# A change to a kernel

A Trainium2 kernel in Tile for eight cores. Each change is traced through the code before it is run; then its result is given, and at the end why.

## The inputs

From the reference program:

~~~python
kernel_name = 'mk_conv_preact_d2_conv_nchw512_e6a6fe'
~~~

The reference program's inputs, by name, type and shape, before any split over the cores:

~~~text
x: bfloat16 [16, 512, 64, 64]
L0_conv_K_w: bfloat16 [49, 512]
L0_conv_K_b: bfloat16 [49]
L0_conv_conv0_w: bfloat16 [512, 512]
L0_conv_conv0_b: bfloat16 [512]
L0_conv_ln_w: bfloat16 [512, 7, 7]
L0_conv_ln_b: bfloat16 [512, 7, 7]
L0_conv_conv1_w: bfloat16 [512, 512]
L0_conv_conv1_b: bfloat16 [512]
L1_conv_WA: bfloat16 [128, 512]
L1_conv_bA: bfloat16 [128]
L1_conv_WB: bfloat16 [128, 512]
L1_conv_bB: bfloat16 [128]
L1_conv_WV: bfloat16 [128, 512]
L1_conv_bV: bfloat16 [128]
L1_conv_WR: bfloat16 [512, 128]
L1_conv_bR: bfloat16 [512]
~~~

## The kernel

This version passes the check below.

~~~python
import numpy as np
from concourse import bass, mybir
from concourse.replica_groups import get_cc_xor_peer_info
F32 = mybir.dt.float32
BF = mybir.dt.bfloat16
ALU = mybir.AluOpType
ACTF = mybir.ActivationFunctionType
AX = mybir.AxisListType
N_CORES = 8
NB = 2
CB = 4
HW = 4096
KK = 49
def input_shard_spec():
    return {"x": (("core_a", "core_b", "hbm"), None, None, None)}
def bc(ap, *shape):
    return ap.to_broadcast(list(shape))
def kernel(tc, ins, outs):
    nc = tc.nc
    out = outs[0].rearrange("b (k p) h w -> b k p (h w)", p=128)
    xin = ins["x"].rearrange("b (k p) h w -> b k p (h w)", p=128)
    eye_np = np.eye(128, dtype=np.float32)
    grp_np = np.kron(np.eye(8), np.ones((16, 16))).astype(np.float32) / 16.0
    m8_np = np.tile(np.eye(8, dtype=np.float32), (16, 1))
    eye_d = nc.inline_tensor(eye_np, name="eyec")
    grp_d = nc.inline_tensor(grp_np, name="grpc")
    m8_d = nc.inline_tensor(m8_np, name="m8c")
    from contextlib import ExitStack
    with ExitStack() as es:
        cst = es.enter_context(tc.sbuf_pool(name="cst", bufs=1))
        big = es.enter_context(tc.sbuf_pool(name="big", bufs=1))
        wrk = es.enter_context(tc.sbuf_pool(name="wrk", bufs=2))
        ps = es.enter_context(tc.psum_pool(name="ps", bufs=1))
        dram = es.enter_context(tc.tile_pool(name="dram", bufs=1, space=bass.MemoryType.DRAM))
        es.enter_context(nc.allow_non_contiguous_dma(reason="small weight loads"))
        ND = 3
        land0 = dram.tile([7, ND, 128, HW // 2], BF, name="land0")
        groups = [list(range(8))]
        def collective(shared, n):
            return tc.collective(replica_groups=groups, shared_outs=shared, sems=n, alternate_barrier_sems=True)
        held = ExitStack()
        es.enter_context(held)
        cc_now = [held.enter_context(collective([land0[:]], ND))]
        def ptile(shape, dt, tag, bufs):
            return ps.tile(shape, dt, name=tag, tag=tag, bufs=bufs)
        eye = cst.tile([128, 128], BF, name="eye")
        eyef = cst.tile([128, 128], F32, name="eyef")
        grp = cst.tile([128, 128], F32, name="grp")
        m8 = cst.tile([128, 8], F32, name="m8")
        grpn = cst.tile([128, 128], F32, name="grpn")
        junk = cst.tile([128, 1024], BF, name="junk")
        zero = cst.tile([128, 1], BF, name="zero")
        nc.vector.memset(zero[:], 0.0)
        onesf = cst.tile([128, 128], F32, name="onesf")
        onesb = cst.tile([128, 128], BF, name="onesb")
        allf = cst.tile([128, 128], F32, name="allf")
        xs_t = [big.tile([128, CB, HW], BF, name=f"x{b}") for b in range(NB)]
        kw_nt = wrk.tile([KK, 512], BF, name="kw_nt", tag="xT", bufs=2)
        nc.sync.dma_start(out=eyef[:], in_=eye_d[:, :])
        nc.sync.dma_start(out=xs_t[0][:, 3, :], in_=xin[0, 3])
        nc.sync.dma_start(out=xs_t[0][:, 0, :], in_=xin[0, 0])
        nc.sync.dma_start(out=grp[:], in_=grp_d[:, :])
        nc.sync.dma_start(out=kw_nt[:], in_=ins["L0_conv_K_w"][:, :])
        nc.sync.dma_start(out=xs_t[0][:, 1, :], in_=xin[0, 1])
        nc.sync.dma_start(out=xs_t[0][:, 2, :], in_=xin[0, 2])
        st_a = big.tile([128, HW], BF, name="st_a", tag="cvn", bufs=2)
        st_b = big.tile([128, 8 * 7 * 64], BF, name="st_b", tag="D", bufs=2)
        kw_n = kw_nt[:]
        w_n = [st_a[:, 2048 * i:2048 * (i + 1)].rearrange("p (o c) -> p o c", c=512) for i in range(2)]
        wabv_n = st_b[:, 512:2048].rearrange("p (i c) -> p i c", c=512)
        wr_n = st_b[:, 2048:2560].rearrange("p (o c) -> p o c", c=128)
        nc.sync.dma_start(out=m8[:], in_=m8_d[:, :])
        for i, wn in enumerate(("L0_conv_conv0_w", "L0_conv_conv1_w")):
            nc.sync.dma_start(out=w_n[i], in_=ins[wn].rearrange("(o p) c -> p o c", p=128))
        def colvec(name):
            t = cst.tile([128, 4], BF, name=name + "_b")
            nc.sync.dma_start(out=t[:], in_=ins[name][:].rearrange("(k p) -> p k", p=128))
            f = cst.tile([128, 4], F32, name=name + "_f")
            nc.vector.tensor_copy(f[:], t[:])
            return f
        b0 = colvec("L0_conv_conv0_b")
        b1 = colvec("L0_conv_conv1_b")
        bR = colvec("L1_conv_bR")
        lnw = cst.tile([128, 4, KK], BF, name="lnw")
        lnb = cst.tile([128, 4, KK], BF, name="lnb")
        nc.sync.dma_start(out=lnw[:], in_=ins["L0_conv_ln_w"].rearrange("(k p) i j -> p k (i j)", p=128))
        nc.sync.dma_start(out=lnb[:], in_=ins["L0_conv_ln_b"].rearrange("(k p) i j -> p k (i j)", p=128))
        babv = cst.tile([1, 384], BF, name="babv")
        for i, n in enumerate(("L1_conv_bA", "L1_conv_bB", "L1_conv_bV")):
            nc.sync.dma_start(out=babv[:, i * 128:(i + 1) * 128], in_=ins[n][:].rearrange("(a m) -> a m", a=1))
        for i, wn in enumerate(("L1_conv_WA", "L1_conv_WB", "L1_conv_WV")):
            nc.sync.dma_start(out=wabv_n[:, i], in_=ins[wn][:, :])
        nc.sync.dma_start(out=wr_n, in_=ins["L1_conv_WR"].rearrange("(o p) c -> p o c", p=128))
        for k in range(CB):
            nc.sync.dma_start(out=xs_t[1][:, k, :], in_=xin[1, k])
        nc.vector.tensor_scalar(grpn[:], grp[:], 1.0 / HW, None, ALU.mult)
        nc.vector.tensor_copy(eye[:], eyef[:])
        nc.vector.memset(onesf[:], 1.0)
        epst = cst.tile([128, 1], F32, name="epst")
        nc.vector.memset(epst[:], 1e-5)
        nc.vector.memset(onesb[:], 1.0)
        nc.vector.memset(allf[:], 1.0 / 128.0)
        def transposed(nat, rows, cols, dst_slice):
            nblk = (cols + 127) // 128
            t = ptile([128, 4, 128], BF, "tp", 2)
            for j in range(nblk):
                nc.tensor.transpose(t[:, j, :rows], nat[:, j * 128:(j + 1) * 128], eye[:rows, :rows])
            nc.scalar.copy(dst_slice, t[:, :nblk, :rows])
        kwT = cst.tile([128, 4, KK], BF, name="kwT")
        w0T = cst.tile([128, 4, 512], BF, name="w0T")
        w1T = cst.tile([128, 4, 512], BF, name="w1T")
        wabvT = cst.tile([128, 4, 384], BF, name="wabvT")
        wrT = cst.tile([128, 512], BF, name="wrT")
        ET = mybir.EngineType
        es.enter_context(tc.manual_schedule(engines={ET.PE, ET.Activation, ET.DVE, ET.SP, ET.Pool}))
        transposed(kw_n, KK, 512, kwT[:])
        def conv_weights(i):
            for o in range(4):
                transposed(w_n[i][:, o], 128, 512, (w0T, w1T)[i][:, :, o * 128:(o + 1) * 128])
        def late_weights():
            for i in range(3):
                transposed(wabv_n[:, i], 128, 512, wabvT[:, :, i * 128:(i + 1) * 128])
            for o in range(4):
                transposed(wr_n[:, o], 128, 128, wrT[:, o * 128:(o + 1) * 128].rearrange("p (a f) -> p a f", a=1))
        def stats_mm(t2, n, gmat, tag="tp", bufs=2):
            pst = ptile([128, 2, n], F32, tag, bufs)
            nc.tensor.matmul(pst[:].rearrange("p a n -> p (a n)"), gmat, t2.rearrange("p a n -> p (a n)"), start=True, stop=True)
            return pst
        def stats_fin(*args):
            for _ in stats_steps(*args):
                pass
        def stats_steps(pst, n, m_out, r_out, tagp):
            nc.vector.tensor_copy(m_out, pst[:, 0])
            var = wrk.tile([128, n], F32, name=tagp + "var")
            nc.vector.tensor_tensor(var[:], m_out, m_out, ALU.mult)
            nc.vector.tensor_tensor(var[:], pst[:, 1], var[:], ALU.subtract)
            nc.vector.tensor_scalar(var[:], var[:], 0.0, 1e-5, ALU.max, ALU.add)
            yield 0.4
            I32 = mybir.dt.int32
            y = wrk.tile([128, n], F32, name=tagp + "y")
            w = wrk.tile([128, n], F32, name=tagp + "w")
            nc.vector.tensor_scalar(y[:].bitcast(I32), var[:].bitcast(I32), 1, None, ALU.arith_shift_right)
            nc.vector.tensor_scalar(y[:].bitcast(I32), y[:].bitcast(I32), -1, 0x5F3759DF, ALU.mult, ALU.add)
            nc.vector.tensor_scalar(var[:], var[:], -0.5, None, ALU.mult)
            for it in range(3):
                yield 0.3
                if n == 1:
                    nc.vector.scalar_tensor_tensor(w[:], y[:], var[:, 0:1], y[:], ALU.mult, ALU.mult)
                else:
                    nc.vector.tensor_tensor(w[:], y[:], y[:], ALU.mult)
                    nc.vector.tensor_tensor(w[:], w[:], var[:], ALU.mult)
                nc.vector.scalar_tensor_tensor(r_out if it == 2 else y[:], w[:], 1.5, y[:], ALU.add, ALU.mult)
        def moments(t2, j, mv):
            nc.vector.tensor_copy(t2[:, 0, j:j + 1], mv[:, 0:1])
            nc.vector.scalar_tensor_tensor(t2[:, 1, j:j + 1], mv[:, 0:1], mv[:, 0:1], mv[:, 1:2], ALU.mult, ALU.add)
        zrow = cst.tile([1, 98], BF, name="zrow")
        nc.vector.memset(zrow[:], 0.0)
        PW = 68
        NR = 9
        PL = NR * PW
        RUN = 8 * PW + 4
        def load(S, k):
            x, m4 = S["x"], S["m4"]
            xp = big.tile([128, 8, NR, PW], BF, name="xp", tag="xp", bufs=2)
            xr = x[:, k, :].rearrange("p (j e w) -> p e j w", e=8, w=64)
            nc.vector.tensor_copy(xp[:, 3:8, 0:8, 4:], xr[:, 0:5])
            nc.vector.tensor_copy(xp[:, 0:3, 1:9, 4:], xr[:, 5:8])
            mk = m4[:, k:k + 1]
            for dst in (xp[:, :, :, 0:4], xp[:, 0:3, 0, 4:], xp[:, 3:8, 8, 4:]):
                zb = bc(zero[:].rearrange("p (a b) -> p a b", a=1) if len(dst.shape) == 3
                        else zero[:].rearrange("p (a b c) -> p a b c", a=1, b=1), *dst.shape)
                nc.vector.tensor_scalar(dst, zb, mk, None, ALU.add)
            xpf = xp[:].rearrange("p a r w -> p (a r w)")
            xs = big.tile([128, 16 * RUN + 8], BF, name="xs", tag="xs", bufs=2)
            def parts(s0, s1):
                for s in range(s0, s1):
                    o0 = (s % 8) * PL + (s // 8) * PW
                    nc.sync.dma_start(out=xs[8 * s:8 * s + 8, :16 * RUN], in_=xpf[:, o0:o0 + RUN])
            return xs, parts
        def taps(S, k, hh):
            GS = S["GS"]
            D = big.tile([128, 8 * 7, 8, 8], BF, name="D", tag="D", bufs=2)
            src = GS[:112, (k * 16 + hh * 8) * 98:(k * 16 + hh * 8 + 8) * 98].rearrange("p (a t) -> p a t", t=14)[:, :, 0:8]
            for c in range(8):
                nc.vector.tensor_scalar(D[:112, :, c, :], src, m8[:112, c:c + 1], None, ALU.mult)
            return D
        def gn1(b, S):
            x = xs_t[b]
            S["t2"] = t2 = wrk.tile([128, 2, CB], F32, name="s1t2")
            if b == 0:
                sa = wrk.tile([128, 2, 6], F32, name="s1sa", bufs=1)
                for i in range(6):
                    k, c = (3, i * 1024) if i < 4 else (2, (i - 2) * 1024)
                    for t in range(2):
                        nc.scalar.activation(junk[:], x[:, k, c:c + 1024], (ACTF.Copy, ACTF.Square)[t],
                                             scale=(1.0 / HW, 1.0 / 64)[t], accum_out=sa[:, t, i:i + 1])
            for k in range(3 if b == 0 else CB):
                n = 4 if b == 0 and k == 2 else 8
                st = wrk.tile([128, 8, 6], F32, name="s1st")
                for j in range(n):
                    nc.vector.bn_stats(st[:, j, :], x[:, k, j * 512:(j + 1) * 512])
                    yield
                mv = wrk.tile([128, 2], F32, name="s1mv")
                nc.vector.bn_aggr(mv[:], st[:, :n].rearrange("p a b -> p (a b)"))
                moments(t2, k, mv)
            if b == 0:
                half = wrk.tile([128, 2], F32, name="s1half", bufs=1)
                nc.vector.tensor_reduce(t2[:, :, 3], sa[:, :, 0:4], AX.X, ALU.add)
                nc.vector.tensor_reduce(half[:], sa[:, :, 4:6], AX.X, ALU.add)
                nc.vector.scalar_tensor_tensor(t2[:, :, 2], t2[:, :, 2], 0.5, half[:], ALU.mult, ALU.add)
        def fill(g, n):
            for _ in range(n):
                next(g, None)
        def front(b, S, more=None):
            x = xs_t[b]
            S["x"] = x
            t2 = S["t2"]
            S["m4"] = m4 = wrk.tile([128, CB], F32, name="m4")
            r4 = wrk.tile([128, CB], F32, name="r4")
            kws = wrk.tile([128, CB, KK], BF, name="kws", bufs=1)
            gts = [dram.tile([8 * n * 98 + 98], BF, name=f"gtaps{n}", bufs=2) for n in (16, 48)]
            for n, gt in zip((16, 48), gts):
                nc.sync.dma_start(out=gt[8 * n * 98:].rearrange("(p f) -> p f", p=1), in_=zrow[:])
            G = wrk.tile([128, CB, 7, 14], BF, name="G", bufs=1)
            nc.vector.memset(G[:, :, :, 0:7], 0.0)
            xTs = {}
            def trans(jj, vec=False):
                tp = ptile([128, 2, 512], BF, ("tp", "cv")[b == 0 and jj % 2], 2)
                for j in range(2):
                    n0 = (jj * 2 + j) * 128
                    for k in range(CB):
                        nc.tensor.transpose(tp[:, j, k * 128:(k + 1) * 128], x[:, k, n0:n0 + 128], eye[:])
                if b == 0:
                    if jj % 8 == 0:
                        xTs["h"] = big.tile([128, 8, 2, 512], BF, name="xTw", tag="xs", bufs=2)
                    xT = xTs["h"][:, jj % 8]
                else:
                    xT = wrk.tile([128, 2, 512], BF, name="xT", tag="xT", bufs=2)[:]
                (nc.vector.tensor_copy if vec else nc.scalar.copy)(xT, tp[:])
                return xT
            if b == 0:
                xT_l = [trans(jj) for jj in range(4)]
            pst = stats_mm(t2[:], CB, grp[:], "lg", 3)
            yield 0.5
            stats_fin(pst, CB, m4[:], r4[:], "s1")
            for k in range(CB):
                nc.vector.tensor_scalar(kws[:, k, :], kwT[:, k, :], r4[:, k:k + 1], None, ALU.mult)
            yield 1
            if b == 0:
                xT_l += [trans(4, True), trans(5)]
            L = big.tile([128, 32, KK], F32, name="L", tag="xp", bufs=2)
            m1c = wrk.tile([128, CB, KK], F32, name="m1c", tag="fm", bufs=1)
            for jj in range(4):
                pk = ptile([128, 8, KK], F32, "lg", 3)
                for j in range(8):
                    n0 = (jj * 8 + j) * 128
                    for k in range(CB):
                        nc.tensor.matmul(pk[:, j, :], x[:, k, n0:n0 + 128], kws[:, k, :], start=k == 0, stop=k == 3)
                nc.vector.tensor_reduce(m1c[:, jj, :], pk[:].rearrange("p j k -> p k j"), AX.X, ALU.max)
                nc.scalar.copy(L[:, jj * 8:(jj + 1) * 8, :], pk[:])
                yield 0.75
            if b == 0:
                xT_l += [trans(jj) for jj in range(6, 8)]
            m1 = wrk.tile([128, KK], F32, name="m1", bufs=1)
            nc.vector.tensor_reduce(m1[:], m1c[:].rearrange("p j k -> p k j"), AX.X, ALU.max)
            yield 1.5
            pm = ptile([KK, 128], F32, "lg", 3)
            nc.tensor.transpose(pm[:], m1[:], eyef[:])
            m49 = wrk.tile([KK, 1], F32, name="m49")
            nc.vector.tensor_reduce(m49[:], pm[:], AX.X, ALU.max)
            dm = wrk.tile([KK, KK], F32, name="dm", bufs=1)
            nc.vector.tensor_scalar(dm[:], eyef[:KK, :KK], m49[:], None, ALU.mult)
            yield 1
            pb = ptile([128, KK], F32, "lg", 3)
            nc.tensor.matmul(pb[:], onesf[:KK, :], dm[:], start=True, stop=True)
            mb = wrk.tile([128, KK], F32, name="mb", bufs=1)
            nc.vector.tensor_copy(mb[:], pb[:])
            P = wrk.tile([128, 32, KK], BF, name="P", bufs=1)
            for jj in range(4):
                js = slice(jj * 8, jj * 8 + 8)
                nc.vector.tensor_tensor(L[:, js], L[:, js], bc(mb[:].rearrange("p (a k) -> p a k", a=1), 128, 8, KK), ALU.subtract)
                nc.scalar.activation(P[:, js], L[:, js], ACTF.Exp)
            yield 1.5
            if b == 0:
                xT_l += [trans(jj, jj % 2 == 0) for jj in range(8, 12)]
            else:
                yield None
            tagn = ("lg", 3) if b == 0 else ("cv", 2)
            acc = ptile([128, 5, KK], F32, *(("acc", 1) if b == 0 else tagn))
            xT_n = None if b == 0 else trans(0)
            for jj in range(16):
                xT = xT_l[jj] if b == 0 else xT_n
                if b == 1 and jj < 15:
                    xT_n = trans(jj + 1, jj % 2 == 1)
                if b == 0 and jj < 4:
                    xT_l.append(trans(12 + jj, jj % 2 == 0))
                if b == 0 and jj == 8:
                    conv_weights(0)
                    S["xs0"], parts = load(S, 0)
                    fill(more, 2)
                for j in range(2):
                    jt = jj * 2 + j
                    for k in range(CB):
                        nc.tensor.matmul(acc[:, k, :], xT[:, j, k * 128:(k + 1) * 128], P[:, jt, :],
                                         start=jt == 0 and k == 0, stop=jt == 31, skip_group_check=True)
                    nc.tensor.matmul(acc[:, 4, :], onesb[:], P[:, jt, :], start=False, stop=jt == 31,
                                     skip_group_check=True)
                yield 0.5
            rs = wrk.tile([128, KK], F32, name="rs", bufs=1)
            nc.vector.reciprocal(rs[:], acc[:, 4, :])
            fm = wrk.tile([128, CB, KK], F32, name="fm", tag="fm", bufs=1)
            nc.vector.tensor_tensor(fm[:], acc[:, :4, :], bc(rs[:].rearrange("p (a k) -> p a k", a=1), 128, CB, KK), ALU.mult)
            yield 0.4
            f = wrk.tile([128, CB, KK], BF, name="f", bufs=1)
            for k in range(CB):
                nc.vector.tensor_scalar(f[:, k, :], fm[:, k, :], m4[:, k:k + 1], r4[:, k:k + 1], ALU.subtract, ALU.mult)
            yield 0.4
            ph = ptile([128, CB, KK], F32, *tagn)
            for o in range(CB):
                for k in range(CB):
                    nc.tensor.matmul(ph[:, o, :], w0T[:, k, o * 128:(o + 1) * 128], f[:, k, :], start=k == 0, stop=k == 3)
            if b == 0:
                parts(0, 14)
            yield 0.4
            h = wrk.tile([128, CB, KK], F32, name="h", bufs=1)
            nc.vector.tensor_tensor(h[:], ph[:], bc(b0[:].rearrange("p (k a) -> p k a", a=1), 128, CB, KK), ALU.add)
            st = wrk.tile([128, 6], F32, name="lst")
            nc.vector.bn_stats(st[:], h[:].rearrange("p a b -> p (a b)"))
            mv = wrk.tile([128, 2], F32, name="lmv")
            nc.vector.bn_aggr(mv[:], st[:])
            t2 = wrk.tile([128, 2, 1], F32, name="lt2")
            moments(t2, 0, mv)
            yield 1
            g = wrk.tile([128, 1], F32, name="lgm")
            r = wrk.tile([128, 1], F32, name="lgr")
            pst = stats_mm(t2[:], 1, allf[:])
            if b == 0:
                conv_weights(1)
            if b == 1:
                S["xs0"], parts = load(S, 0)
                parts(0, 14)
                yield 0.4
            yield from stats_steps(pst, 1, g[:], r[:], "l")
            nc.vector.tensor_scalar(h[:], h[:], g[:, 0:1], r[:], ALU.subtract, ALU.mult)
            yield 0.3
            nc.vector.tensor_tensor(h[:], h[:], lnw[:], ALU.mult)
            nc.vector.tensor_tensor(h[:], h[:], lnb[:], ALU.add)
            hr = wrk.tile([128, CB, KK], BF, name="hr", bufs=1)
            yield 0.3
            nc.vector.tensor_scalar(hr[:], h[:], 0.0, None, ALU.max)
            yield 1
            pg = ptile([128, CB, KK], F32, *tagn)
            for o in range(CB):
                for k in range(CB):
                    nc.tensor.matmul(pg[:, o, :], w1T[:, k, o * 128:(o + 1) * 128], hr[:, k, :], start=k == 0, stop=k == 3)
            gf = wrk.tile([128, CB, KK], F32, name="gf", bufs=1)
            nc.vector.tensor_tensor(gf[:], pg[:], bc(b1[:].rearrange("p (k a) -> p k a", a=1), 128, CB, KK), ALU.add)
            for dy in range(7):
                nc.vector.tensor_tensor(G[:, :, :, 13 - dy], gf[:, :, 7 * dy:7 * dy + 7],
                                        bc(r4[:].rearrange("p (k a) -> p k a", a=1), 128, CB, 7), ALU.mult)
                if dy == 3:
                    yield 0.3
            gtv = [gt[:8 * n * 98].rearrange("(c k g t) -> c k g t", c=8, g=16, t=98) for n, gt in zip((16, 48), gts)]
            for k in range(CB):
                (nc.gpsimd if b == 0 and k else nc.sync).dma_start(
                    out=gtv[k > 0][:, max(k - 1, 0)], in_=G[:, k].rearrange("p w t -> p (w t)"))
            S["cy"] = cy = wrk.tile([128, CB], F32, name="cy")
            nc.vector.tensor_reduce(cy[:], G[:].rearrange("p k a w -> p k (a w)"), AX.X, ALU.add)
            nc.vector.scalar_tensor_tensor(cy[:], cy[:], -1.0, m4[:], ALU.mult, ALU.mult)
            if b == 0:
                fill(more, 8)
            yield 2
            S["GS"] = GS = big.tile([128, 64 * 98], BF, name="GS")
            for part, (n, gt) in enumerate(zip((16, 48), gts)):
                for s in range(14):
                    o0 = 13 - s
                    ((nc.sync, nc.gpsimd, nc.scalar)[s % (3 - part)] if b == 0 else nc.sync).dma_start(
                        out=GS[8 * s:8 * s + 8, (0, 1568)[part]:(1568, 6272)[part]],
                        in_=gt[o0:o0 + 8 * n * 98].rearrange("(c f) -> c f", c=8))
            if b == 0:
                late_weights()
            yield 1
        def gn2(S, k0, k1):
            n = k1 - k0
            if k0 == 0:
                S["ws"] = wrk.tile([128, CB, 384], BF, name="ws", bufs=1)
                S["nm"] = wrk.tile([128, CB], BF, name="nm")
            ws, nm = S["ws"], S["nm"]
            t2 = wrk.tile([128, 2, n], F32, name=f"s2t2{n}")
            nc.vector.tensor_reduce(t2[:, 0], S["ysum"][:, k0:k1], AX.X, ALU.add)
            nc.vector.tensor_reduce(t2[:, 1], S["yss"][:, k0:k1], AX.X, ALU.add)
            m = wrk.tile([128, n], F32, name=f"s2m{n}")
            r = wrk.tile([128, n], F32, name=f"s2r{n}")
            pst = stats_mm(t2[:], n, grpn[:])
            stats_fin(pst, n, m[:], r[:], f"s2{n}")
            for k in range(k0, k1):
                nc.vector.tensor_scalar(ws[:, k, :], wabvT[:, k, :], r[:, k - k0:k - k0 + 1], None, ALU.mult)
            nc.vector.tensor_scalar(nm[:, k0:k1], m[:], -1.0, None, ALU.mult)
        def finish_steps(S, k, cvn):
            x, cy, ysum, yss = S["x"], S["cy"], S["ysum"], S["yss"]
            xv = x[:, k, :].rearrange("p (r u w) -> p u r w", u=8, w=64)
            cv = cvn[:].rearrange("p (u r w) -> p u r w", u=8, w=64)
            def square(i):
                for u in (2 * i, 2 * i + 1):
                    nc.scalar.activation(junk[:, :512].rearrange("p (r w) -> p r w", w=64), xv[:, u], ACTF.Square, accum_out=yss[:, k, u:u + 1])
            for i in range(4):
                for u in (2 * i, 2 * i + 1):
                    nc.vector.scalar_tensor_tensor(xv[:, u], cv[:, u], cy[:, k:k + 1], xv[:, u], ALU.add, ALU.add,
                                                   accum_out=ysum[:, k, u:u + 1])
                if i:
                    square(i - 1)
                yield
            square(3)
            yield
            if k == 2:
                gn2(S, 0, 3)
        def conv(SS):
            items = [(S, k) for S in SS for k in range(CB)]
            xs_n = SS[0]["xs0"]
            Dn = taps(SS[0], 0, 0)
            fin = iter(())
            yield
            for it, (S, k) in enumerate(items):
                nxt = items[it + 1] if it + 1 < len(items) else None
                xs = xs_n
                cvn = big.tile([128, HW], BF, name="cvn", tag="cvn", bufs=2)
                for G2 in range(8):
                    if G2 % 4 == 0:
                        D = Dn
                    if G2 == 0:
                        Dn = taps(S, k, 1)
                    if G2 == 1 and nxt:
                        xs_n, parts = load(*nxt)
                    if G2 >= 2 and k > 0:
                        next(fin, None)
                    elif G2 in (2, 3):
                        fill(fin, 2 if G2 == 2 else 3)
                    if G2 == 6 and nxt:
                        Dn2 = taps(*nxt, 0)
                    pc = ptile([128, 512], F32, "cv", 2)
                    for w in range(7):
                        for t in range(2):
                            g = 2 * G2 + t
                            st = g * RUN + w + 1
                            nc.tensor.matmul(
                                pc[64 * t:64 * t + 64, :],
                                D[:112, (g % 8) * 7 + w].rearrange("p c u -> p (c u)"),
                                xs[:112, st:st + 8 * PW].rearrange("p (r w) -> p r w", w=PW)[:, :, :64],
                                start=w == 0, stop=w == 6, tile_position=(0, 64 * t), skip_group_check=True)
                    stg = wrk.tile([128, 512], BF, name="stg", bufs=3)
                    nc.scalar.copy(stg[:], pc[:])
                    if 1 <= G2 <= 3 and nxt:
                        parts(5 * G2 - 5, min(5 * G2, 14))
                    for t in range(2):
                        g = 2 * G2 + t
                        q = nc.gpsimd if S is SS0 else nc.scalar if t and G2 in (0, 7) else nc.sync
                        q.dma_start(out=cvn[g:128:16, :], in_=stg[64 * t:64 * t + 64, :])
                    if G2 == 7 and nxt:
                        Dn = Dn2
                    yield
                fin = finish_steps(S, k, cvn)
            SS[0]["conv_done"] = True
            for _ in fin:
                yield
        brow = cst.tile([128, 384], BF, name="brow")
        nc.vector.memset(brow[:], 0.0)
        def back(b, S):
            y, ws, nm = S["x"], S["ws"], S["nm"]
            pqs = {}
            def logits(step, k0, k1):
                if k0 == 0:
                    tag, n = ("cv", 2) if b == 1 and step % 5 >= 3 else ("lg", 3)
                    pqs[step] = ptile([128, 3, 128], F32, tag, n)
                pqf = pqs[step][:].rearrange("p a b -> p (a b)")
                for k in range(k0, k1):
                    nc.tensor.matmul(pqf, y[:, k, step * 128:(step + 1) * 128], ws[:, k, :], start=k == 0, stop=False)
            ahead = 5 if b == 1 else 3
            for step in range(ahead):
                logits(step, 0, 3)
            yield 0
            gn2(S, 3, 4)
            yield 1
            def bias_row():
                pbr = ptile([1, 384], F32, "tp", 2)
                for k in range(CB):
                    nc.tensor.matmul(pbr[:], nm[:, k:k + 1], ws[:, k, :], start=k == 0, stop=k == 3)
                nc.vector.tensor_tensor(brow[0:1, :], pbr[:], babv[:], ALU.add)
            yield 0.5
            V = big.tile([128, HW], BF, name="V", tag="xp", bufs=2)
            pgd = ptile([128, 128], F32, "acc", 1)
            st = {}
            vns = {}
            for step in range(35):
                if step < 32:
                    if step == 0:
                        bias_row()
                        for s in range(ahead):
                            logits(s, 3, 4)
                    elif step >= ahead:
                        logits(step, 0, 4)
                    pq = pqs.pop(step)
                    pqf = pq[:].rearrange("p a b -> p (a b)")
                    nc.tensor.matmul(pqf, onesb[:], brow[:], start=False, stop=True)
                    nmx = wrk.tile([128, 2], F32, name="nmx", bufs=4)
                    nc.vector.tensor_reduce(nmx[:], pq[:, 1:3, :], AX.X, ALU.max, negate=True)
                    eb = wrk.tile([128, 2, 128], BF, name="eb", bufs=3)
                    sm = wrk.tile([128, 2], F32, name="sm", bufs=4)
                    for t in range(2):
                        nc.scalar.activation(eb[:, t, :], pq[:, 1 + t, :], ACTF.Exp, bias=nmx[:, t:t + 1],
                                             accum_out=sm[:, t:t + 1])
                    st[step] = (pq, eb, sm)
                if 1 <= step <= 32:
                    pq, eb, sm = st[step - 1]
                    j = step - 1
                    if j % 4 == 0:
                        vns[j // 4] = wrk.tile([128, 4, 128], BF, name="vn")
                    rsm = wrk.tile([128, 2], F32, name="rsm", bufs=4)
                    nc.vector.reciprocal(rsm[:], sm[:])
                    a = wrk.tile([128, 128], BF, name="a", bufs=4)
                    if j % 2:
                        nc.scalar.activation(a[:], pq[:, 0, :], ACTF.Copy, scale=rsm[:, 0:1])
                    else:
                        nc.vector.tensor_scalar(a[:], pq[:, 0, :], rsm[:, 0:1], None, ALU.mult)
                    nc.vector.tensor_scalar(vns[j // 4][:, j % 4, :], eb[:, 1, :], rsm[:, 1:2], None, ALU.mult)
                    st[j] = (a, eb)
                if step >= 3:
                    j = step - 3
                    a, eb = st.pop(j)
                    nc.tensor.matmul(pgd[:], a[:], eb[:, 0, :], start=j == 0, stop=j == 31)
                    if j % 4 == 3:
                        tv = ptile([128, 4, 128], BF, "tp", 2)
                        vn = vns.pop(j // 4)
                        for i in range(4):
                            nc.tensor.transpose(tv[:, i, :], vn[:, i, :], eye[:])
                        nc.scalar.copy(V[:, (j // 4) * 512:(j // 4 + 1) * 512], tv[:].rearrange("p a b -> p (a b)"))
                yield 0.12
            gd = wrk.tile([128, 128], BF, name="gd", bufs=1)
            nc.vector.tensor_copy(gd[:], pgd[:])
            pm = ptile([128, 512], F32, "lg", 3)
            nc.tensor.matmul(pm[:], gd[:], wrT[:], start=True, stop=True)
            m2T = wrk.tile([128, 512], BF, name="m2T", bufs=1)
            nc.vector.tensor_copy(m2T[:], pm[:])
            for k in range(CB):
                for j in range(8):
                    tag, n = ("cv", 2) if b == 1 and j % 5 >= 3 else ("lg", 3)
                    po = ptile([128, 512], F32, tag, n)
                    sl = y[:, k, j * 512:(j + 1) * 512]
                    on_act = j % 2 == 1
                    nc.tensor.matmul(po[:], m2T[:, k * 128:(k + 1) * 128], V[:, j * 512:(j + 1) * 512], start=True, stop=not on_act)
                    if on_act:
                        nc.tensor.matmul(po[:], eye[:], sl, start=False, stop=True)
                        nc.scalar.activation(sl, po[:], ACTF.Identity, bias=bR[:, k:k + 1])
                    else:
                        nc.vector.scalar_tensor_tensor(sl, po[:], bR[:, k:k + 1], sl, ALU.add, ALU.add)
                    if b == 1 and j % 2 == 1:
                        ship1(4 * k + j // 2, y)
                    if b == 0 and j % 4 == 3:
                        ship0(2 * k + j // 4, y, y[:, k, piece(j // 4)[1]])
                    yield 0.12
        H2 = HW // 2
        CUTS = ((0, 48), (48, 96), (96, 128))
        def piece(i):
            return i // 2, slice((i % 2) * H2, (i % 2 + 1) * H2)
        def increments(arm, senders=range(1, 8)):
            return sum(bin(get_cc_xor_peer_info(arm.logical + q, q).peer_dma_mask).count("1") for q in senders)
        def send(arm, cc, slot, dst, src):
            pi = get_cc_xor_peer_info(arm.logical, arm.logical % 8)
            cc.remote_dma(dst, src, remote_sem=slot, pid=pi.peer_pid,
                          routing_id=pi.peer_routing_id, dma_engine_mask=pi.peer_dma_mask)
        def in_dram(i):
            return lambda r: land0[r - 1, i]
        def in_x0(r):
            return xs_t[0][:, (r - 1) // 2, ((r - 1) % 2) * H2:((r - 1) % 2 + 1) * H2]
        def arms():
            return tc.SwitchCoreId([mybir.EngineType.Pool], n=128)
        def own(b, i, y):
            k, cols = piece(i)
            nc.gpsimd.dma_start(out=out[b, k][:, cols], in_=y[:, k, cols])
        def ship0(i, y, src):
            cc = cc_now[0]
            for arm in arms():
                r = arm.logical % 8
                if r == 0:
                    own(0, i, y)
                    if i == 0:
                        cc.wait_entry_barrier(synchronizes=[])
                    if i < ND:
                        cc.wait_inc(cc.sems[i], increments(arm), acquire=[in_dram(i)(q) for q in range(1, 8)])
                elif i < ND:
                    send(arm, cc, cc.sems[i], in_dram(i)(r), src)
        def open_again(arm, cc, i):
            for q in range(1, 8):
                pi = get_cc_xor_peer_info(arm.logical, q)
                cc.remote_sem_update(cc.sems[6 + i % 3], pid=pi.peer_pid, routing_id=pi.peer_routing_id,
                                     dma_engine_mask=pi.peer_dma_mask & -pi.peer_dma_mask, release=[place1[i](q)],
                                     local_sem=cc.sems[11])
        def ship1(u, y):
            cc = cc_now[0]
            i, h = u // 2, u % 2
            k, cols = u // 4, slice(u % 4 * 1024, u % 4 * 1024 + 1024)
            arrived = cc.sems[u % 6]
            def at(r):
                return place1[i](r)[:, h * 1024:h * 1024 + 1024]
            for arm in arms():
                r = arm.logical % 8
                if r == 0:
                    if u == 0:
                        open_again(arm, cc, 2)
                    cc.wait_inc(arrived, increments(arm), acquire=[at(q) for q in range(1, 8)])
                    for q in range(1, 8):
                        nc.gpsimd.dma_start(out=out[2 * q + 1, k][:, cols], in_=at(q))
                        if q == 1 and h == 1 and 1 <= i <= 5:
                            open_again(arm, cc, i + 2)
                    if u >= 8:
                        own(1, u - 8, y)
                    if u == 15:
                        cc.wait_inc(cc.sems[11], 42, block_collective=True)
                else:
                    if i >= 2 and h == 0:
                        cc.wait_inc(cc.sems[6 + i % 3], 1, block_collective=True)
                    send(arm, cc, arrived, at(r), y[:, k, cols])
        every = range(1, 8)
        def quarter(j):
            n = 2 * ND + j
            return n // 4, slice(n % 4 * 1024, n % 4 * 1024 + 1024)
        def in_turn(j):
            def place(r):
                n = j % 2 * 7 + r - 1
                return xs_t[0][:, n // 4, n % 4 * 1024:n % 4 * 1024 + 1024]
            return place
        parked = [(i, q, lo, hi) for i in range(ND) for q in every for lo, hi in CUTS]
        def unpark(cuts):
            for i, q, lo, hi in cuts:
                k, cols = piece(i)
                nc.gpsimd.dma_start(out=out[2 * q, k][lo:hi, cols], in_=in_dram(i)(q)[lo:hi])
        def rounds(cc, y, js, sem0, lead, step):
            for arm in arms():
                r = arm.logical % 8
                if r == 0:
                    unpark(parked[lead[0]:lead[1]])
                    cc.wait_entry_barrier(synchronizes=[])
                    at = lead[1]
                for j in js:
                    arrived, may = cc.sems[sem0 + j % 2], sem0 + 2 + j % 2
                    place = in_turn(j)
                    k, cols = quarter(j)
                    if r == 0:
                        cc.wait_inc(arrived, increments(arm), acquire=[place(q) for q in every])
                        for q in every:
                            nc.gpsimd.dma_start(out=out[2 * q, k][:, cols], in_=place(q))
                        unpark(parked[at:at + step])
                        at += step
                        if j + 2 in js:
                            for q in every:
                                pi = get_cc_xor_peer_info(arm.logical, q)
                                cc.remote_sem_update(cc.sems[may], pid=pi.peer_pid, routing_id=pi.peer_routing_id,
                                                     dma_engine_mask=pi.peer_dma_mask & -pi.peer_dma_mask,
                                                     release=[place(q)], local_sem=cc.sems[4])
                    else:
                        if j - 2 in js:
                            cc.wait_inc(cc.sems[may], 1, block_collective=True)
                        send(arm, cc, arrived, place(r), y[:, k, cols])
                if r == 0 and len(js) > 2:
                    cc.wait_inc(cc.sems[4], 7 * (len(js) - 2), block_collective=True)
        def rest0(y):
            held.close()
            with collective([y[:]], 5) as cc:
                rounds(cc, y, range(8), 0, (0, 12), 5)
        def drain(g):
            for _ in g:
                pass
        def weave(main, aux, rate=1.0):
            due = 0.0
            for n in main:
                if n is None:
                    return
                due += n * rate
                while due >= 1.0:
                    next(aux, None)
                    due -= 1.0
        SS = [{}, {}]
        SS0 = SS[0]
        for b in range(NB):
            SS[b]["ysum"] = wrk.tile([128, CB, 8], F32, name="ysum")
            SS[b]["yss"] = wrk.tile([128, CB, 8], F32, name="yss")
        drain(gn1(0, SS[0]))
        g1 = gn1(1, SS[1])
        drain(front(0, SS[0], g1))
        cs = conv(SS[:1])
        next(cs)
        for i in range(14):
            next(cs)
            fill(g1, 2 if i < 8 else 1)
        fill(g1, 40)
        f1 = front(1, SS[1])
        weave(f1, cs)
        while "conv_done" not in SS[0]:
            next(cs)
        fill(f1, 4)
        for _ in cs:
            fill(f1, 1)
        bk0 = back(0, SS[0])
        for n in (1, 1, 1):
            next(bk0)
            fill(f1, n)
        weave(f1, bk0, 2.5)
        cs = conv(SS[1:])
        next(cs)
        weave(bk0, cs, 1.5)
        rest0(xs_t[0])
        drain(cs)
        xa = [big.tile([128, 4, H2], BF, name=f"la{i}", tag="xs", bufs=2) for i in range(2)]
        ca = [big.tile([128, 2, H2], BF, name=f"lc{i}", tag="cvn", bufs=2) for i in range(2)]
        ga = big.tile([128, 3, H2], BF, name="lg_s", tag="GS")
        def in_xa(r):
            return xa[(r - 1) // 4][:, (r - 1) % 4]
        def in_ca(r):
            return ca[(r - 1) // 2][:, (r - 1) % 2] if r < 5 else ga[:, r - 5]
        place1 = [(in_xa, in_ca, in_x0)[i % 3] for i in range(2 * CB)]
        shared = [xs_t[0][:]] + [t[:] for t in xa + ca + [ga]]
        cc_now[0] = held.enter_context(collective(shared, 13))
        rounds(cc_now[0], xs_t[0], range(8, 10), 9, (52, 63), 0)
        drain(back(1, SS[1]))
        held.close()
~~~

## The check

Each version is built for the chip and then run in the instruction-level simulator with its race detector on. The run must end, and the outputs must be finite and agree with the reference within bounds. A version can fail by a data race, a semaphore race, a deadlock, NaN or inf, wrong values, a read of memory that it has not written, or a refusal by the build. The simulator fills memory that was never written with NaN and refuses most reads of bytes that still belong to an earlier tile. Tile gives a tile its slot at its first write; tiles of one tag take their slots in the order in which the code first writes them, while other ready work may be reordered; a deadlock over slots is found when the kernel is built.

## Change 1, to the kernel above

~~~diff
--- before.py
+++ after.py
@@ -49,6 +49,7 @@
         m8 = cst.tile([128, 8], F32, name="m8")
         grpn = cst.tile([128, 128], F32, name="grpn")
         junk = cst.tile([128, 1024], BF, name="junk")
+        spare = cst.tile([128, 6 * 512], BF, name="spare")
         zero = cst.tile([128, 1], BF, name="zero")
         nc.vector.memset(zero[:], 0.0)
         onesf = cst.tile([128, 128], F32, name="onesf")
~~~

### Trace

1. The diff has one hunk. After `junk` it adds `spare = cst.tile([128, 6 * 512], BF, name="spare")`: pool `cst` (`bufs=1`), a tag of its own, 128 partitions, 3072 bf16 elements, 6144 bytes per partition. No instruction, semaphore, PSUM bank or index is altered.

2. Uses of the new name. No other printed line names `spare`, so nothing reads or writes it. No race, no NaN and no read of unwritten bytes can come from it. `junk`, `zero` and `onesf` keep their names and shapes. What remains is room: does SBUF hold 6144 more bytes per partition? The Trainium skill's SBUF page gives 224 KiB active less 16 KiB of DMA-descriptor scratch, about 208 KiB or 212992 bytes. Slots are rounded up to 32 bytes below.

3. `cst` before the change.
   - `eye` 256, `eyef` 512, `grp` 512, `m8` 32, `grpn` 512, `junk` 2048, `zero` 32: 3904.
   - `onesf` 512, `onesb` 256, `allf` 512: 5184.
   - Three `colvec` calls, two 32-byte tiles each, 192: 5376.
   - `lnw` and `lnb` 416 each: 6208. `babv` 768, `epst` 32: 7008.
   - `kwT` 416, `w0T` and `w1T` 4096 each, `wabvT` 3072, `wrT` 1024: 19712.
   - `zrow` 224, `brow` 768: 20704.

4. `big`, each tag at its largest tile times `bufs`.
   - `x0`, `x1`: 2 × 4 × 4096 × 2 = 65536.
   - `cvn`: 2 × 8192 = 16384. `D`: 2 × 7168 = 14336.
   - `xp`: the largest is 8 × 9 × 68 × 2 = 9792 (`V` 8192, `L` 6272), so 19584.
   - `xs`: `RUN` = 548, (16 × 548 + 8) × 2 = 17552, rounded to 17568, twice 35136.
   - `GS`: 64 × 98 × 2 = 12544; the later `ga` is 12288 and shares it.
   - Sum: 163520.

5. `wrk`, two buffers unless stated.
   - `xT` 4096; the `var`/`y`/`w` triples under four prefixes, 4 × 192 = 768: 4864.
   - `s1t2` 64, `s1sa` 64, `s1st` 384, `s1mv` 64, `s1half` 32, `m4` and `r4` 128: 5600.
   - `kws` 416, `G` 800, `fm` 800, `m1` 224, `m49` 64, `dm` 224, `mb` 224, `P` 3136, `rs` 224, `f` 416, `h` 800: 12928.
   - `lst`, `lmv`, `lt2`, `lgm`, `lgr` 320; `hr` 416; `gf` 800; `cy` 64: 14528.
   - `ws` 3072, `nm` 64, the `s2t2`, `s2m`, `s2r` tiles 384: 18048.
   - `stg` 3072, `nmx` 128, `eb` 1536, `sm` 128, `vn` 2048, `rsm` 128, `a` 1024: 26112.
   - `gd` 256, `m2T` 1024, `ysum` and `yss` 512: 27904.

6. Total before: 20704 + 163520 + 27904 = 212128, which leaves 864 bytes under 212992. This agrees with the kernel having been built. After: 212128 + 6144 = 218272, which is 5280 bytes over. Rounding cannot account for that: dropping all padding saves far less than 5 KiB, since most of the bytes are in slots that are already multiples of 32.

7. Could pools give bytes back to one another? `cst`, `big` and `wrk` are all entered in the same `ExitStack` and stay open to the end, so their ranges are disjoint. `cst` has one buffer per tag, and `spare` shares its tag with no other tile.

8. Could a tile that is never written cost nothing? A tile takes its slot at its first write, and `spare` has none. However, the tag's `bufs` slots, sized to the largest tile of the tag, are what the pool must set aside, and `tile()` declares that tag with its shape. If the reservation follows the declared tags, the bytes count. Whether the builder skips a tag without any write is not in the printed lines; this is the one open route to a pass.

9. Other places. PSUM is untouched: `tp` 2, `cv` 2, `lg` 3, `acc` 1 make 8 banks as before. The DRAM pool, the collective's `shared_outs` and the semaphore counts do not change. If the tile costs no space, the program behaves as it did.

10. Weighing: the sole fault is space, 218272 bytes against 212992, met in the build before anything runs. The doubt is whether an unwritten tile is reserved. The forecast is a refusal by the build for lack of SBUF.

Verdict before the run: the build refuses it (chance of passing: 20 in 100).

### Result

The version was refused by the build.

~~~text
ValueError: Not enough space for pool "wrk" with 27.25 kb per partition, max_allocated=0 in MemoryType.SB. There was 21.9375 kb per partition left
Pool allocated at kernel.py:42
~~~

## Why change 1 failed

Another version passed the same check. Against the failing version:

~~~diff
--- before.py
+++ after.py
@@ -49,7 +49,6 @@
         m8 = cst.tile([128, 8], F32, name="m8")
         grpn = cst.tile([128, 128], F32, name="grpn")
         junk = cst.tile([128, 1024], BF, name="junk")
-        spare = cst.tile([128, 6 * 512], BF, name="spare")
         zero = cst.tile([128, 1], BF, name="zero")
         nc.vector.memset(zero[:], 0.0)
         onesf = cst.tile([128, 128], F32, name="onesf")
@@ -450,8 +449,8 @@
                                 start=w == 0, stop=w == 6, tile_position=(0, 64 * t), skip_group_check=True)
                     stg = wrk.tile([128, 512], BF, name="stg", bufs=3)
                     nc.scalar.copy(stg[:], pc[:])
-                    if 1 <= G2 <= 3 and nxt:
-                        parts(5 * G2 - 5, min(5 * G2, 14))
+                    if 1 <= G2 <= 5 and nxt:
+                        parts(3 * G2 - 3, min(3 * G2, 14))
                     for t in range(2):
                         g = 2 * G2 + t
                         q = nc.gpsimd if S is SS0 else nc.scalar if t and G2 in (0, 7) else nc.sync
~~~

The added line `spare = cst.tile([128, 6 * 512], BF, name="spare")` has its own tag in `cst`, which has `bufs=1`. It takes 3072 × 2 = 6144 bytes per partition (6 KiB), although no instruction writes or reads it.

The message gives the sum. `wrk` needs 27.25 KiB = 27904 bytes, and 21.9375 KiB = 22464 bytes are left, so it falls short by 5440 bytes. Without `spare`, 22464 + 6144 = 28608 bytes would be left and `wrk` would fit with 704 to spare.

`wrk` is named because it is the pool that no longer fits, not because any tile in it changed. All three SBUF pools stay open together in one `ExitStack`, so no range is reused between them.

The rule comes from the message and the code: a pool must fit whole in what remains, and a declared tile with a tag of its own counts at its full shape, times `bufs`, even if it is never written. The skill's SBUF page gives the budget, about 208 KiB per partition after the descriptor scratch.

The repair deletes the `spare` line, which cures the shortage.

On a chip. The build refuses this version, so no program exists and nothing reaches a chip.

The trace in hindsight. Steps 2 to 6 decided it: `spare` is unused, so only room matters, and the room is short. Step 5's 27904 bytes for `wrk` equals the message's 27.25 KiB exactly.

Step 6 is off by 160 bytes. It says "leaves 864 bytes" and "5280 bytes over"; the message gives 27904 − 22464 = 5440 over, so 704 were free before. The printed tiles sum as stated in steps 3 and 4, and with `spare`'s 6144 and the 22464 left they make 212832, not 212992; no printed line names the other 160.

The result settles step 8's doubt: the unwritten tile is reserved. Step 8 rested on unseen builder behaviour and said so.

To carry over. When a change adds a tile with a tag of its own to a pool of a kernel whose SBUF is nearly full, add up all open pools in bytes per partition, and count the new tile in full, times `bufs`, even if nothing writes it. The pool that the refusal names may be another one than the pool that grew.
